# A change to a kernel

A Trainium2 kernel in raw Bass. Each change is traced through the code before it is run; then its result is given, and at the end why.

## The inputs

From the reference program:

~~~python
kernel_name = 'mk_seq_postln_d1_jaxref_r4_c37fb6'
~~~

The reference program's inputs, by name, type and shape:

~~~text
L0_attn_x: float32 [4, 2048, 256]
L0_attn_w_in: float32 [768, 256]
L0_attn_b_in: float32 [768]
L0_attn_w_out: float32 [256, 256]
L0_attn_b_out: float32 [256]
L0_attn_w1: float32 [1024, 256]
L0_attn_b1: float32 [1024]
L0_attn_w2: float32 [256, 1024]
L0_attn_b2: float32 [256]
L0_attn_ln1_g: float32 [256]
L0_attn_ln1_b: float32 [256]
L0_attn_ln2_g: float32 [256]
L0_attn_ln2_b: float32 [256]
L0_ffn_gate_W: float32 [8, 256]
L0_ffn_gate_b: float32 [8]
L0_ffn_wi_W: float32 [1024, 256]
L0_ffn_wi_b: float32 [1024]
L0_ffn_wo_W: float32 [256, 1024]
L0_ffn_wo_b: float32 [256]
L0_ffn_lora_A: float32 [8, 4, 256]
L0_ffn_lora_B: float32 [8, 1024, 4]
~~~

## The kernel

This version passes the check below. Parts that the changes do not touch are left out, as marked.

~~~python
from contextlib import ExitStack
import concourse.bass as bass
from concourse import mybir
F32 = mybir.dt.float32
F32R = mybir.dt.float32r
ALU = mybir.AluOpType
ACT = mybir.ActivationFunctionType
AX = mybir.AxisListType
P = 128
B, T, D = 4, 2048, 256
H, HD = 16, 16
STRIDE = 8
F = 1024
E, R = 8, 4
EPS = 1e-5
NT = T // P
KT = D // P
LAST = B - 1
FT = F // P
NQ = NT // STRIDE
QW = NQ * P
AT = 2
NA = NT // AT
AW = AT * P
XB = 4
CT = 4
NC = NT // CT
CW = CT * P
PAIRS = H // 2
PR = 2 * HD
VW = HD + 1
HROWS = 3 * HD
SROWS = HROWS + 2
HALF = P // 2
UNITS = 2 * NQ
PIECES = T // 512
MPP = NQ * PIECES
KK = NT // 2
STEPS_B = PAIRS * KK
SLOTS = 3
LEAD = MPP + MPP // 2
EARLY = LEAD
ER = E * R
UROWS = 3 * ER + 2
GW = 2 * (E + ER)
LAG = 2
RING = 3
ROWS = 3
NPICK = 12
FIRST, BIAS_AT, MEND, GROUPS = 6, 10, 14, 25
CHUNKS = [2, 3, 4, 5, 6, 7, 0, 1]
PLACE = {c: q for q, c in enumerate(CHUNKS)}
BLOCKS, PHASE = [], []
# ... lines 54 to 59 left out
    PHASE += [("attention", _b)] * len(_beside)
BLOCKS += [("F", B - 1, 3), ("M", B - 1, 0), ("F", B - 1, 2), ("F", B - 1, 0)]
PHASE += [("tail", B - 1)] * 4
BLOCK_OF = {s: k for k, s in enumerate(BLOCKS)}
ITEMS = FT * len(BLOCKS)
ROW_OF = [k % ROWS for k in range(len(BLOCKS) - 1)] + [(len(BLOCKS) - 3) % ROWS]
def blocks_of(what, b):
    return [k for k, s in enumerate(PHASE) if s == (what, b)]
def build_steps():
    steps = []
    put = steps.append
    pending = []
    def down(half):
        if len(pending) <= LAG:
            return
        i = pending[0]
        put(("dn", i, half))
        if half == 1:
            pending.pop(0)
            if i % FT == FT - 1:
                put(("sum", i // FT))
    def drain():
        while pending:
            i = pending.pop(0)
            put(("dn", i, 0))
            put(("dn", i, 1))
            if i % FT == FT - 1:
                put(("sum", i // FT))
    def piece(b, q, part):
        c = CHUNKS[q]
        if part == 0:
            if q + 1 < NA:
                put(("pb", b, CHUNKS[q + 1]))
            put(("pk", b, c))
            if q and CHUNKS[q - 1]:
                put(("stx", b, CHUNKS[q - 1]))
            elif q:
                put(("stq", b))
        elif part == 1:
            put(("pv", b, c, 0))
            put(("stk", b, c))
            if q + 2 < NA and (b or q != 2):
                put(("pa", b, CHUNKS[q + 2]))
            if c:
                put(("xc", b, c))
        else:
            if q + 1 < NA:
                put(("pt", b, CHUNKS[q + 1]))
            put(("pv", b, c, 1))
            put(("vx", b, c))
            if c == 0:
                put(("pq", b))
            if q and q + XB - 1 < NA:
                put(("ldx", b, CHUNKS[q + XB - 1]))
    def pieces(b):
        return [(b, q, part) for q in range(NA) for part in range(3)]
    def out_chain(b):
        return [[("ot", b, PAIRS - 1), ("os", b, PAIRS - 1)], [("ott", b)], [("opj", b)], [("stg", b)]]
    def after(k, f, at):
        if k < 0:
            return
        what = BLOCKS[k][0]
        if f == 2:
            put(("la", k))
        if what == "M" and f == at:
            put(("lb", k))
        if what == "F" and f in (3, 4):
            put(("lf", k, f - 3))
        if f == (at + 1 if what == "M" else 5):
            put(("st", k))
    def rows_in(k, f, at):
        if f == (3 if k == 1 else 0) and BLOCKS[k][0] == "M":
            put(("ld", k))
        if f == at and PHASE[k][0] != "tail" and k + 2 < len(BLOCKS) - 1 and BLOCKS[k + 2][0] == "F":
            put(("ld", k + 2))
    mine = [0]
    def mx(b):
        m = mine[0]
        if m < PAIRS * MPP:
            put(("mx", b, m // MPP, m % MPP))
            mine[0] += 1
            if m % MPP == MPP - 1:
                put(("ng", b, m // MPP))
    def projection(b):
        blocks = blocks_of("projection", b)
        todo = pieces(b)
        extra, weights = {}, {}
        if b == 0:
            k = blocks[0]
            now = {0: (5, 6, 7), 1: (8, 9)}
            for j in range(9):
                piece(*todo.pop(0))
                for g in now.get(j, ()):
                    put(("wt", g))
                for s in {5: [("l2a", k), ("bi", 0)], 6: [("l2b", k), ("bi", 1), ("tn", k, 0)], 7: [("tn", k, 1)],
                          8: [("pa", b, CHUNKS[4])]}.get(j, []):
                    put(s)
            weights = {0: (10, 11), 1: (12, 13)}
            for g in range(MEND, GROUPS):
                weights[2 + g - MEND] = (g,)
            share = [3, 2, 3, 2, 3, 2]
            twos = (10, 12, 14, 16, 17, 19)
        else:
            k = blocks[1]
            for j, s in enumerate(out_chain(b - 1)):
                extra.setdefault(j, []).extend(s)
            for j, s in {3: [("l2l", k)], 5: [("l2a", k)], 6: [("l2b", k)]}.items():
                extra.setdefault(j, []).extend(s)
            share = [2] * 7 + [4] + [2] * 4
            twos = (16, 17, 24, 25, 32, 33)
        n = FT * len(blocks)
        ended = None
        for j in range(n):
            i = FT * blocks[0] + j
            k, f = i // FT, i % FT
            ready = k + 1
            usual = BLOCKS[ready][0] if not (b and j < FT) else None
            now = [todo.pop(0) for _ in range(min(share[j] if j < len(share) else 0, len(todo)))]
            put(("up", i, 0))
            put(("up", i, 1))
            pending.append(i)
            if now:
                piece(*now.pop(0))
            for g in weights.get(j, ()):
                put(("wt", g))
            if usual == "F" and f == 7:
                put(("pi", ready))
            down(0)
            if usual == "M" and f == 7:
                put(("tn", ready, 1))
            if j == n - 1:
                put(("sc", b, 0, 0))
                mx(b)
            down(1)
            put(("ev", i))
            if b and j == 7:
                put(("tn", ready, 0))
            if now:
                piece(*now.pop(0))
            if b and j == 7:
                put(("tn", ready, 1))
            while now:
                piece(*now.pop(0))
            for s in extra.get(j, []):
                put(s)
            if usual == "M":
                for s in {0 if j >= FT else 2: [("l2l", ready)], 3: [("l2a", ready)], 4: [("l2b", ready)],
                          6: [("tn", ready, 0)]}.get(f, []):
                    put(s)
            elif usual == "F":
                for s in {2: [("tn", ready, 0)], 3: [("tn", ready, 1), ("xw", ready)], 4: [("ga", ready)],
                          5: [("pick", ready, 0), ("pick", ready, 1)], 6: [("pick", ready, 2), ("pick", ready, 3)]}.get(f, []):
                    put(s)
            after(k - 1, f, 5)
            rows_in(k, f, 7)
            if ended is None and not todo:
                ended = j
            if ended is not None:
                if j == ended + 1:
                    put(("stx", b, CHUNKS[-1]))
                if j in (ended + 2, ended + 4, ended + 10):
                    put(("kld", b, (ended + 2, ended + 4, ended + 10).index(j)))
                if j in twos:
                    mx(b)
                    mx(b)
                if j == n - 4:
                    put(("mt", b, 0))
                    put(("mtd", b, 0))
        assert mine[0] == EARLY + 1, mine
    def attention(b):
        blocks = blocks_of("attention", b)
        n = FT * len(blocks)
        def scores(s):
            put(("sc", b, s // KK, s % KK))
        def maxima(s):
            if mine[0] < s + LEAD + 1:
                mx(b)
        def weighted(s):
            if s >= 0:
                put(("at", b, s // KK, s % KK))
                if s % KK == KK - 1:
                    put(("or", b, s // KK))
        alone, late = [], []
        def turns(s):
            p, kk = s // KK, s % KK
            if p and kk == 1:
                alone.append([("ot", b, p - 1)])
            if kk == 4 and p + 1 < PAIRS:
                alone.insert(0, [("mt", b, p + 1), ("mtd", b, p + 1)])
        def turned_out(s, taken):
            if alone and (alone[0][0][0] == "mt" or len(blocks) == 2 or s % KK in (0, 7) or not taken):
                for one in alone.pop(0):
                    put(one)
                    if one[0] == "ot":
                        late.append(("os", *one[1:]))
                return True
            return taken
        def moves(s):
# ... lines 258 to 262 left out
            if b + 1 < B:
                if s == 6 * KK + 1:
                    for q in range(XB):
                        put(("ldx", b + 1, CHUNKS[q]))
                for at, one in ((53, ("pa", b + 1, CHUNKS[0])), (55, ("pb", b + 1, CHUNKS[0])), (58, ("pt", b + 1, CHUNKS[0])),
                                (60, ("pa", b + 1, CHUNKS[1]))):
                    if s == at:
                        put(one)
        def step(s):
            if s % 2 == 0:
                weighted(s - 2)
                weighted(s - 1)
            scores(s)
            maxima(s)
            turns(s)
            moves(s)
            while late:
                put(late.pop(0))
        s, hook = 1, []
        places = [(0, 2, 4, 7)] * 2 if len(blocks) == 2 else [(0, 2, 3, 7), (0, 1, 3, 7), (1, 2, 4, 7)]
        for quarter in range(4 * n):
# ... lines 284 to 302 left out
            elif part == 2:
                down(0)
                hook = dict(zip(at, ([("tn", ready, 0)], [("tn", ready, 1), ("xw", ready)], [("ga", ready)], [("pi", ready)]))).get(f, [])
                taken = bool(hook)
                if hook and hook[0][0] == "pi" and alone and alone[0][0][0] == "mt":
# ... lines 308 to 323 left out
    def tail(b):
        first, middle, third, last = blocks_of("tail", b)
        def items(k, extra, ended):
            for f in range(FT):
# ... lines 328 to 335 left out
                else:
                    put(("up", i, 1))
                    down(0)
                    if k == first and f == 7:
                        put(("tn", k + 1, 1))
                    down(1)
                put(("ev", i))
                for s in extra.get(f, []):
                    put(s)
                after(ended, f, 4)
        chain = out_chain(b)
        items(first, {0: [("l2l", middle)] + chain[0], 1: chain[1], 2: chain[2], 3: chain[3], 4: [("l2a", middle)],
                      5: [("ld", middle), ("l2b", middle)], 6: [("tn", middle, 0)]}, first - 1)
        items(middle, {0: [("ld", third)], 3: [("tn", third, 0)], 4: [("tn", third, 1), ("xw", third)], 5: [("ga", third)],
                       6: [("pick", third, 0), ("pick", third, 1)], 7: [("pick", third, 2), ("pick", third, 3)]}, first)
        items(third, {1: [("la", middle)], 3: [("lb", middle)], 4: [("tn", last, 0)], 5: [("tn", last, 1), ("xw", last)],
                      6: [("ga", last), ("pick", last, 0), ("pick", last, 1)], 7: [("pick", last, 2), ("pick", last, 3)]}, -1)
        items(last, {}, third)
# ... lines 354 to 359 left out
        for h in range(2):
            put(("fb", h))
    put(("ldx", 0, CHUNKS[0]))
    put(("lw", 0))
    put(("ldx", 0, CHUNKS[1]))
    put(("lw", 1))
    put(("ldx", 0, CHUNKS[2]))
    put(("ldx", 0, CHUNKS[3]))
    put(("lw", 2))
    put(("pa", 0, CHUNKS[0]))
    put(("pb", 0, CHUNKS[0]))
    put(("pt", 0, CHUNKS[0]))
    put(("pa", 0, CHUNKS[1]))
    put(("setup",))
    for b in range(B):
# ... lines 375 to 379 left out
STEPS = build_steps()
COUNT = {}
_kinds = {}
for _s in STEPS:
    _kinds[_s[0]] = _kinds.get(_s[0], 0) + 1
    assert _s not in COUNT, _s
    COUNT[_s] = _kinds[_s[0]]
def N(*step):
    return COUNT[step]
def before(*step):
    kind = [s for s in STEPS if s[0] == step[0]]
    return kind[COUNT[step] - 2]
LN, LN_STEPS = {}, []
for _s in STEPS:
    if _s[0] in ("l2a", "la"):
        LN[_s] = len(LN)
        LN_STEPS.append(_s)
NORMED, FINAL = {}, {}
for _s in STEPS:
    if _s[0] == "l2b" or (_s[0] == "lb" and BLOCKS[_s[1]][0] == "M"):
        NORMED[_s] = CT * (len(NORMED) + 1)
    elif _s[0] == "lf":
        FINAL[_s[1:]] = AT * (len(FINAL) + 1)
IN, MX, OUT, UP, DOWN, KQ = 3, 2, 4, 5, 6, 2
ALONE = ("tn", "ga", "pi", "mt", "ot", "ott", "opj")
def bank_of(k):
    if k < FIRST:
        return (2, 0, 1, 3, 4, 5)[k]
    if k < MEND:
        return OUT + k % 4 if k < BIAS_AT else DOWN + k % 2
    return OUT
BANK, EARLIER = {}, {}
_latest = {}
_beside = False
for _s in STEPS:
# ... lines 415 to 422 left out
    elif _w in ALONE:
        _banks = [UP if _beside else OUT]
    elif _w == "pt":
        _banks = [IN]
    elif _w in ("pk", "pq"):
        _banks = [KQ]
    elif _w == "pv":
        _banks = [_s[3]]
    elif _w == "mx":
# ... lines 432 to 448 left out
def at_first(b, c):
    return b == 0 and c // 2 == BLOCKS[0][2]
X1_STORE, XS_STORE, XLOAD = {}, {}, {}
_n, _m, _l = [0] * 2, [0] * XB, [0] * XB
for _s in STEPS:
    if _s[0] == "stx":
        if not at_first(*_s[1:]):
            _k = sum(_n) % 2
# ... lines 457 to 460 left out
        XS_STORE[_s[1:]] = (_k, 16 * _m[_k])
    if _s[0] == "ldx":
        _k = PLACE[_s[2]] % XB
        _l[_k] += 1
        XLOAD[_s[1:]] = (_k, 16 * _l[_k])
ROW_STORE, ROW_LOAD, ROW_FREE = {}, {}, {}
# ... lines 467 to 477 left out
KCP, KCP_AT = [0] * SLOTS, {}
# ... lines 479 to 483 left out
KCP = [_n // B for _n in KCP]
COLS, BIN_DONE, CVB = 1, 8, 15
A_SETUP = 25
def setup_groups():
    g = [("qk", k) for k in range(KT)] + [("wout", 0)] + [("vo", k) for k in range(KT)] + [("crow", 0)]
    g += [("upM", i) for i in range(4)] + [("dnM", i) for i in range(4)]
    g += [("dnF", i) for i in range(4)] + [("upF", i) for i in range(4)]
    g += [("ga", 0), ("bst", 0), ("bst", 1)]
    return g
SG = setup_groups()
assert len(SG) == GROUPS
def casts(k):
    return k + 1 + (2 <= k < 5)
def lows(k):
    if k < FIRST:
        return BIN_DONE + (1, 2, 5, 3, 4, 9)[k]
    return D_FIRST + min(k, GROUPS - 3) - FIRST + 1 + 9 * (k >= BIAS_AT) + 5 * (k >= GROUPS - 3)
D_FIRST = lows(FIRST - 1)
D_SETUP = lows(GROUPS - 1)
def attention_ffn_kernel(nc, x, w_in, b_in, w_out, b_out, w1, b1, w2, b2, ln1_g, ln1_b, ln2_g, ln2_b,
                         gate_W, gate_b, wi_W, wi_b, wo_W, wo_b, lora_A, lora_B, out):
    ctx = ExitStack()
    with ctx:
        top = [nc.sbuf_base]
        def place(name, shape, dt, at=None):
            size = 4
            for n in shape[1:]:
                size *= n
            size = -(-size // 32) * 32
            if at is None:
                at = -(-top[0] // 32) * 32
                top[0] = at + size
            return nc.alloc_sbuf_tensor_at(name, shape, dt, offset=at), at + size
        def keep(name, shape, dt=F32):
            return place(name, shape, dt)[0]
        def sem(name):
            return ctx.enter_context(nc.semaphore(name))
# ... lines 521 to 572 left out
        SLOT = 9216
# ... lines 574 to 590 left out
        def stage(at, limit, *items):
            tiles = []
            for name, shape in items:
                t, at = place(name, shape, F32, at)
                tiles.append(t)
            assert at <= limit, (items, at, limit)
            return tiles
# ... lines 598 to 606 left out
        ps = ctx.enter_context(nc.psum_tensor("ps", [P, 8, 512], F32))
        x1_d = nc.dram_tensor("x1_d", [B, P, NQ, STRIDE, D], F32, kind="Internal").ap()
        xs_d = nc.dram_tensor("xs_d", [B, P, NQ, STRIDE, D], F32, kind="Internal").ap()
        y_d = nc.dram_tensor("y_d", [B, P, NQ, STRIDE, D], F32, kind="Internal").ap()
        k_d = nc.dram_tensor("k_d", [H, HROWS, T], F32, kind="Internal").ap()
        q_d = nc.dram_tensor("q_d", [H, HROWS, QW], F32, kind="Internal").ap()
        ones_d = nc.dram_tensor("ones_d", [2, T], F32, kind="Internal").ap()
# ... lines 614 to 616 left out
        p_const, p_ident = sem("p_const"), sem("p_ident")
        d_setup, a_setup, pe_setup = sem("d_setup"), sem("a_setup"), sem("pe_setup")
        xld = [sem(f"xld{i}") for i in range(XB)]
        x1st = [sem(f"x1st{i}") for i in range(2)]
# ... lines 621 to 652 left out
        up_done, act_done, hi_done, lo_done = sem("up_done"), sem("act_done"), sem("hi_done"), sem("lo_done")
# ... lines 654 to 658 left out
        def rows_bc(v):
            return v.rearrange("(a d) -> a d", a=1).to_broadcast([P, v.shape[0]])
        def tiles_of(t):
            return t.rearrange("p (t j) d -> p t j d", t=2)
        def flat(t):
            return t.rearrange("p t d -> p (t d)")
        block = ctx.enter_context(nc.Block())
        @block.sync
        def _(sp):
# ... lines 668 to 691 left out
            def step(what, *a):
                b = a[0] if a else None
                if what == "lw":
                    load_weights(b)
                elif what == "ldx":
                    c = a[1]
                    q = PLACE[c]
                    if q >= XB:
                        k, n = XS_STORE[(b, CHUNKS[q - XB])]
                        sp.wait_ge(xsst[k], n)
                    elif b:
                        sp.wait_ge(score_done, N("sc", b - 1, 5, KK - 1))
                    k, n = XLOAD[(b, c)]
                    sp.dma_start(xin[k][:], x_v[b, :, :, c, :]).then_inc(xld[k], 16)
                elif what == "stk":
                    c = a[1]
                    n = N("pk", b, c)
                    sp.wait_ge(kh_done, KT * n)
                    sp.wait_ge(kl_done, KT * n)
# ... lines 711 to 718 left out
                elif what == "stq":
# ... lines 720 to 722 left out
                    for m in range(KT):
                        for blk, part in enumerate((0, 0, 1)):
                            sp.dma_start(q_d[PAIRS * m:PAIRS * (m + 1), HD * blk:HD * (blk + 1), :], qstage[m][:, part, :].bitcast(F32)).then_inc(stq, 16)
                elif what == "stx":
                    c = a[1]
                    if not at_first(b, c):
                        sp.wait_ge(x1_done, N("stx", b, c))
                        k, n = X1_STORE[(b, c)]
                        sp.dma_start(x1_d[b, :, :, c, :], x1o[k][:]).then_inc(x1st[k], 16)
                    sp.wait_ge(xs_done, N("stx", b, c))
                    k, n = XS_STORE[(b, c)]
                    sp.dma_start(xs_d[b, :, :, c, :], xin[k][:]).then_inc(xsst[k], 16)
                elif what == "kld":
                    p = a[1]
                    i = p % SLOTS
                    if p == 0:
                        n = N("pk", b, CHUNKS[-1])
                        for j in range(2):
                            sp.wait_ge(stw[j], 48 * KT * (n // 2))
                        sp.wait_ge(stq, 48 * KT * N("pq", b))
                        sp.wait_ge(vmm_done, N("vx", b, CHUNKS[-1]))
                        if b == 0:
                            sp.wait_ge(onesw, 16)
# ... lines 746 to 775 left out
                elif what == "l2l":
# ... lines 777 to 783 left out
                    m = N("l2l", a[0])
                    sp.wait_ge(turn_done, N("tn", before("l2a", a[0])[1], 1))
                    if m == 1:
                        sp.wait_ge(xs_done, 2)
# ... lines 788 to 833 left out
        def _(pool):
# ... lines 835 to 843 left out
            def step(what, *a):
                b = a[0] if a else None
                if what == "pa":
                    n = N("pa", b, a[1])
                    i = (n - 1) % 2
                    pool.wait_ge(avare_done, n)
                    nc.gpsimd.tensor_tensor(arstd[:, i, :], avare[:, i, :], mhalf[:, 0:AT], ALU.pow).then_inc(arstd_done, 1)
                elif what == "xc":
                    c = a[1]
                    n = N("xc", b, c)
                    x_c = xin[PLACE[c] % XB]
                    if n > 4:
# ... lines 856 to 860 left out
                    if n == 1:
                        pool.wait_ge(d_setup, D_FIRST)
                    x1 = tiles_of(x1in[:])[:, :, c % 2, :] if at_first(b, c) else x1o[(n - 1) % 2][:]
                    nc.gpsimd.tensor_tensor(x1, x_c[:], crow[:, None, :].to_broadcast([P, AT, D]), ALU.add
                                            ).then_inc(xc_done, 1)
                    pool.wait_ge(anorm_done, AT * N("pb", b, c))
                    pool.wait_ge(xc_done, n)
                    if n == 1:
                        pool.wait_ge(wload[11], 16)
                    nc.gpsimd.tensor_tensor(x_c[:], x_c[:], brow[:, None, :].to_broadcast([P, AT, D]), ALU.add).then_inc(xb_done, 1)
                elif what == "vx" and a[1]:
                    c = a[1]
                    n = N("xc", b, c)
                    x_c = xin[PLACE[c] % XB]
                    pool.wait_ge(x1_done, n)
# ... lines 876 to 890 left out
                elif what == "opj":
# ... lines 892 to 895 left out
                    nc.gpsimd.tensor_tensor(xg[:], xg[:], x1, ALU.add).then_inc(xsg_done, 1)
                elif what in ("l2a", "la"):
                    k = LN[(what, a[0])]
                    pool.wait_ge(vare_done, k + 1)
# ... lines 900 to 911 left out
                elif what == "xw":
                    if N("xw", a[0]) == 1:
                        pool.wait_ge(wload[12], 32)
                    pool.wait_ge(turn_done, N("tn", a[0], 1))
                    y = rows[ROW_OF[a[0]]]
                    nc.gpsimd.tensor_tensor(y[:], y[:], wob[:, None, :].to_broadcast([P, CT, D]), ALU.add).then_inc(xw_done, 1)
# ... lines 918 to 924 left out
        def _(act):
            def group(k):
# ... lines 927 to 934 left out
                    elif what == "qk":
                        act.wait_ge(d_setup, COLS)
                        nc.scalar.activation(wa[0][:, i, 0:512], bank, ACT.Copy, scale=cols[:, G1 + i:G1 + i + 1]
                                             ).then_inc(a_setup, 1)
# ... lines 939 to 956 left out
            def setup():
                for k in range(FIRST - 1):
                    group(k)
                act.wait_ge(d_setup, BIN_DONE)
            def step(what, *a):
                b = a[0] if a else None
                if what == "setup":
                    setup()
                elif what == "wt":
                    group(b)
                elif what == "pt":
                    n = N("pt", b, a[1])
                    act.wait_ge(ta_done, n)
                    if PLACE[a[1]] >= 2:
                        act.wait_ge(vmm_done, n - 2)
                    elif b and PLACE[a[1]] == 0:
                        act.wait_ge(score_done, N("sc", b - 1, 6, KK - 1))
                    nc.scalar.activation(xt[(n - 1) % 2][0][:].rearrange("p k n -> p (k n)"), ps[:, IN, :],
                                         ACT.Copy).then_inc(tah_done, 1)
                elif what == "pk":
                    n = N("pk", b, a[1])
                    i = (n - 1) % 2
                    act.wait_ge(kmm_done, n)
                    if n > 2:
                        act.wait_ge(stw[i], 48 * KT * ((n - 1) // 2))
                    if b and PLACE[a[1]] == 0:
                        act.wait_ge(score_done, N("sc", b - 1, PAIRS - 1, KK - 1))
                    for m in range(KT):
                        nc.scalar.activation(kst[i][:, m, :], ps[:, KQ, AW * m:AW * (m + 1)],
                                             ACT.Identity, bias=cols[:, BIN + KT + m:BIN + KT + m + 1]).then_inc(kh_done, 1)
                elif what == "vx":
                    c = a[1]
                    act.wait_ge(vmm_done, N("vx", b, c))
                    if b and PLACE[c] == 0:
                        act.wait_ge(av_done, N("at", b - 1, PAIRS - 1, KK - 1))
                    elif PLACE[c] == 0:
                        act.wait_ge(onesw, 16)
                    nc.scalar.activation(
                        vals[:, AT * c * H * VW:AT * (c + 1) * H * VW].rearrange("p (h v) -> p h v", v=VW)[:, :, 0:HD],
                        ps[:, 0:2, 0:D].rearrange("p t (h v) -> p t h v", v=HD), ACT.Copy).then_inc(vcp_done, 1)
                elif what == "pq":
                    n = N("pq", b)
                    act.wait_ge(qmm_done, n)
                    if b:
                        act.wait_ge(xsgst, 16 * b)
                        act.wait_ge(x1gst, 16 * b)
                    for m in range(KT):
                        nc.scalar.activation(qf[m][:], ps[:, KQ, QW * m:QW * (m + 1)], ACT.Identity, scale=float(HD) ** -0.5,
                                             bias=cols[:, QB + m:QB + m + 1]).then_inc(qf_done, 1)
                elif what == "mt":
                    n = N("mt", *a)
                    act.wait_ge(mturn_done, n)
                    if n > 1:
                        act.wait_ge(mcp, 32 * (n - 1))
                    nc.scalar.activation(mT[:], ps[0:2 * UNITS, BANK[(what, *a)], 0:P], ACT.Copy).then_inc(mt_done, 1)
                elif what == "ot":
                    n = N("ot", *a)
                    act.wait_ge(oturn_done, n)
                    if n > 1:
                        act.wait_ge(otok_done, NQ * (n - 1))
                    nc.scalar.activation(osum[:], ps[:, BANK[(what, *a)], 0:NQ * P].rearrange(
                        "p (t i e v) -> p t i e v", t=NQ, i=2, e=2)[:, :, :, :, 0:VW], ACT.Copy).then_inc(otc_done, 1)
                elif what == "sc":
                    n = N("sc", *a)
                    act.wait_ge(score_done, n)
                    if a[1:] == (0, 0):
                        act.wait_ge(turn_done, N("tn", BLOCK_OF[("M", b, 3)], 1))
                    elif a[1:] == (0, 1):
                        if b:
                            act.wait_ge(oproj_done, b)
                    else:
                        act.wait_ge(av_done, n - 2)
                    nc.scalar.activation(prob[(n - 1) % 2][:].rearrange("p e i q -> p (e i q)"),
                                         ps[:, 0:2, :].rearrange("p a n -> p (a n)"), ACT.Exp).then_inc(exp_done, 1)
                elif what == "tn":
                    k, part = a
                    act.wait_ge(turn_done, N("tn", k, part))
                    if k >= 2 and part == 0:
                        act.wait_ge(up_done, FT * (k - 1))
                    nc.scalar.activation(turned[k % 2][0][:, part, :], ps[:, BANK[(what, *a)], :], ACT.Copy).then_inc(turnh_done, 1)
                elif what == "ott":
                    act.wait_ge(ott_done, N("ott", b))
                    if b:
                        act.wait_ge(oproj_done, b)
                    act.wait_ge(av_done, N("at", b, PAIRS - 1, KK - 1))
                    nc.scalar.activation(ot[0][:].rearrange("p k q -> p (k q)"), ps[:, BANK[(what, *a)], :], ACT.Copy).then_inc(oth_done, 1)
                elif what == "ga":
                    n = N("ga", a[0])
                    act.wait_ge(gate_done, n)
                    if n > 1:
                        act.wait_ge(pick_done, NPICK * (n - 1))
                    nc.scalar.activation(gcopy[:], ps[:, BANK[(what, *a)], 0:CT * GW].rearrange("p (t g) -> p t g", t=CT), ACT.Copy
                                         ).then_inc(gatec_done, 1)
                elif what == "pi":
                    n = N("pi", a[0])
                    act.wait_ge(pickt_done, n)
                    if n > 1:
                        act.wait_ge(up_done, FT * (before("pi", a[0])[1] + 1))
                    nc.scalar.activation(ust[:], ps[0:UROWS, BANK[(what, *a)], :], ACT.Copy).then_inc(ust_done, 1)
                elif what == "up" and a[1] == 1:
                    i = a[0]
                    act.wait_ge(up_done, i + 1)
                    if i >= 2:
                        act.wait_ge(lo_done, i - 1)
                    if BLOCKS[i // FT][0] == "M":
                        f = i % FT
                        nc.scalar.activation(gel[i % 2][:], ps[:, UP, :], ACT.Gelu, bias=cols[:, B1C + f:B1C + f + 1]).then_inc(act_done, 1)
                    else:
                        nc.scalar.activation(gel[i % 2][:], ps[:, UP, :], ACT.Relu).then_inc(act_done, 1)
                elif what == "ev":
                    i = a[0]
                    act.wait_ge(act_done, i + 1)
                    if i >= RING:
                        act.wait_ge(down_done, i - RING + 1)
                    nc.scalar.activation(hid[i % RING][0][:], gel[i % 2][:], ACT.Copy).then_inc(hi_done, 1)
            for s in STEPS:
                step(*s)
        @block.vector
        def _(dve):
            chain = [0]
            def link(ins, hold=True):
                chain[0] += 1
                ins.then_inc(d_setup, 1)
                if hold:
                    dve.wait_ge(d_setup, chain[0])
            def setup():
                dve.wait_ge(p_ident, 2)
                dve.wait_ge(vturn, 1)
                link(nc.vector.tensor_copy(cols[:, 0:18], ps[:, 7, 0:18]))
                assert chain[0] == COLS
                dve.wait_ge(wload[0], 16)
                dve.wait_ge(wload[2], 32)
                for m in range(6):
                    link(nc.vector.tensor_tensor_reduce(out=junk[:], in0=nwin[:, m, :], in1=lnb[:, 0, :], scale=1.0, scalar=0.0,
                                                        op0=ALU.mult, op1=ALU.add, accum_out=cols[:, BINS + m:BINS + m + 1]))
                link(nc.vector.tensor_tensor(cols[:, BIN:BIN + 6], cols[:, BIN:BIN + 6], cols[:, BINS:BINS + 6], ALU.add))
                assert chain[0] == BIN_DONE
                for k in (0, 1, 3, 4, 2):
                    group(k)
                dve.wait_ge(p_const, 2 + E)
                for k in range(KT):
                    link(nc.vector.tensor_scalar(cvb[:, k, :], vals[:, 0:P], cols[:, BIN + 4 + k:BIN + 5 + k], None, ALU.mult))
                assert chain[0] == CVB
                link(nc.vector.tensor_scalar(cols[:, QB:QB + KT], cols[:, BIN:BIN + KT], float(HD) ** -0.5, None, ALU.mult))
            def biases(half):
                if half == 0:
                    dve.wait_ge(wload[4], 16)
                    dve.wait_ge(wload[10], 16)
                for m in range(4 * half, 4 * half + 4):
                    link(nc.vector.tensor_tensor_reduce(out=junk[:], in0=nw1[:, m, :], in1=lnb[:, 1, :], scale=1.0, scalar=0.0,
                                                        op0=ALU.mult, op1=ALU.add, accum_out=cols[:, B1S + m:B1S + m + 1]))
                if half == 1:
                    link(nc.vector.tensor_tensor(cols[:, B1C:B1C + FT], cols[:, B1C:B1C + FT], cols[:, B1S:B1S + FT], ALU.add))
            def lora():
                dve.wait_ge(wload[9], 32)
                src = nlb[:].rearrange("p e m r -> p m e r")
                def third(i):
                    return lbs[:, :, ER * i:ER * i + ER].rearrange("p m (e r) -> p m e r", r=R)
                link(nc.vector.tensor_copy(third(0).bitcast(F32R), src))
                link(nc.vector.tensor_copy(lbs[:, :, ER:2 * ER], lbs[:, :, 0:ER]))
                link(nc.vector.tensor_tensor(third(2).bitcast(F32R), src, third(0), ALU.subtract))
                link(nc.vector.tensor_copy(lbs[:, :, 3 * ER].bitcast(F32R), wibc[:]))
                link(nc.vector.tensor_tensor(lbs[:, :, 3 * ER + 1].bitcast(F32R), wibc[:], lbs[:, :, 3 * ER], ALU.subtract))
            def group(k):
                what, i = SG[k]
                if what == "bst":
                    return
                dve.wait_ge(pe_setup, k + 1)
                dve.wait_ge(a_setup, casts(k))
                bank = ps[:, bank_of(k), :]
                if what == "crow":
                    link(nc.vector.tensor_tensor(crow[:], bank[:, 0:D], boutr[:], ALU.add), False)
                elif what == "wout":
                    link(nc.vector.tensor_tensor(wo[1][:].rearrange("p k d -> p (k d)"), bank,
                                                 wo[0][:].rearrange("p k d -> p (k d)"), ALU.subtract), False)
                elif what in ("qk", "vo"):
                    o = 0 if what == "qk" else 512
                    link(nc.vector.scalar_tensor_tensor(out=wa[1][:, i, o:o + 512], in0=bank, scalar=cols[:, G1 + i:G1 + i + 1],
                                                        in1=wa[0][:, i, o:o + 512], op0=ALU.mult, op1=ALU.subtract), False)
                elif what == "upM":
                    kt, o = i // 2, 512 * (i % 2)
                    link(nc.vector.scalar_tensor_tensor(out=wup["M"][1][:, kt, o:o + 512], in0=bank,
                                                        scalar=cols[:, G2 + kt:G2 + kt + 1], in1=wup["M"][0][:, kt, o:o + 512],
                                                        op0=ALU.mult, op1=ALU.subtract), False)
                elif what == "upF":
                    kt, o = i // 2, 512 * (i % 2)
                    link(nc.vector.tensor_tensor(wup["F"][1][:, kt, o:o + 512], bank, wup["F"][0][:, kt, o:o + 512],
                                                 ALU.subtract), False)
                elif what in ("dnM", "dnF"):
                    w = wdn[what[2]]
                    link(nc.vector.tensor_tensor(w[1][:, 2 * i:2 * i + 2, :].rearrange("p k d -> p (k d)"), bank,
                                                 w[0][:, 2 * i:2 * i + 2, :].rearrange("p k d -> p (k d)"), ALU.subtract), False)
                elif what == "ga":
# ... lines 1150 to 1152 left out
                    lora()
                assert chain[0] == lows(k), (k, chain[0], lows(k))
            def ln_a(k, y):
                j = k % 2
# ... lines 1157 to 1159 left out
                if k >= 2:
# ... lines 1161 to 1163 left out
                    else:
                        dve.wait_ge(norm_done, NORMED[("l2b" if what == "l2a" else "lb", blk)])
                for i in range(CT):
                    nc.vector.bn_aggr(mv[:, j, i, :], stats[:, j, i, :]).then_inc(aggr_done, 1)
# ... lines 1168 to 1171 left out
            def ln_b(k, y):
                j = k % 2
                dve.wait_ge(rstd_done, k + 1)
                for i in range(CT):
                    nc.vector.tensor_scalar(y[:, i, :], y[:, i, :], mv[:, j, i, 0:1], rstd[:, j, i:i + 1],
                                            ALU.subtract, ALU.mult).then_inc(norm_done, 1)
# ... lines 1178 to 1184 left out
                def then(ins, steps=steps):
                    ins.then_inc(pick_done, 1)
                    steps[0] = steps[0] + 1
                    dve.wait_ge(pick_done, steps[0])
# ... lines 1189 to 1209 left out
            def step(what, *a):
# ... lines 1211 to 1213 left out
                elif what == "wt":
                    group(b)
                elif what == "bi":
                    biases(b)
                elif what == "pa":
                    c = a[1]
                    n = N("pa", b, c)
                    i = (n - 1) % 2
                    k, v = XLOAD[(b, c)]
# ... lines 1223 to 1229 left out
                    nc.vector.tensor_scalar(avare[:, i, :], amv[:, i, :, 1], EPS, None, ALU.add).then_inc(avare_done, 1)
                elif what == "pb":
                    c = a[1]
                    n = N("pb", b, c)
                    i = (n - 1) % 2
                    dve.wait_ge(arstd_done, n)
                    if n > 1:
                        dve.wait_ge(ta_done, n - 1)
                    for t in range(AT):
                        nc.vector.tensor_scalar(xn[t][:], xin[PLACE[c] % XB][:, t, :], amv[:, i, t, 0:1], arstd[:, i, t:t + 1],
                                                ALU.subtract, ALU.mult).then_inc(anorm_done, 1)
                elif what == "pt":
                    n = N("pt", b, a[1])
                    t = xt[(n - 1) % 2]
                    dve.wait_ge(tah_done, n)
                    nc.vector.tensor_tensor(t[1][:].rearrange("p k n -> p (k n)"), ps[:, IN, :],
                                            t[0][:].rearrange("p k n -> p (k n)"), ALU.subtract).then_inc(tal_done, 1)
                elif what == "pk":
                    n = N("pk", b, a[1])
                    i = (n - 1) % 2
                    for m in range(KT):
                        dve.wait_ge(kh_done, KT * n)
                        nc.vector.scalar_tensor_tensor(
                            out=kst[i][:, KT + m, :], in0=ps[:, KQ, AW * m:AW * (m + 1)],
                            scalar=cols[:, BIN + KT + m:BIN + KT + m + 1], in1=kst[i][:, m, :],
                            op0=ALU.add, op1=ALU.subtract).then_inc(kl_done, 1)
                elif what == "vx" and a[1]:
                    c = a[1]
                    n = N("xc", b, c)
                    x1 = tiles_of(x1in[:])[:, :, c % 2, :] if at_first(b, c) else x1o[(n - 1) % 2][:]
                    dve.wait_ge(xc_done, n)
                    dve.wait_ge(vcp_done, N("vx", b, c))
                    nc.vector.tensor_tensor(x1, x1, ps[:, 0:2, D:2 * D], ALU.add).then_inc(x1_done, 1)
                elif what == "pq":
# ... lines 1264 to 1322 left out
                elif what == "opj":
# ... lines 1324 to 1326 left out
                    nc.vector.tensor_tensor(x1, x1g[:], ps[:, BANK[(what, *a)], :].rearrange("p (t d) -> p t d", t=NQ), ALU.add
                                            ).then_inc(x1g_done, 1)
                elif what == "l2a":
                    if a[0]:
                        dve.wait_ge(x1ld, 16 * N("l2l", *a))
                    else:
                        dve.wait_ge(x1_done, 2)
                    if PHASE[a[0]][0] == "tail":
                        dve.wait_ge(x1g_done, N("opj", LAST))
                    ln_a(LN[("l2a", *a)], x1in)
                elif what == "l2b":
                    if a[0] == 0:
                        dve.wait_ge(xs_done, 2)
                    if PHASE[a[0]][0] == "tail":
                        dve.wait_ge(xsg_done, N("opj", LAST))
                    ln_b(LN[("l2a", *a)], x1in)
                elif what == "tn":
                    k, part = a
                    dve.wait_ge(turnh_done, N("tn", k, part))
                    nc.vector.tensor_tensor(turned[k % 2][1][:, part, :], ps[:, BANK[(what, *a)], :], turned[k % 2][0][:, part, :],
                                            ALU.subtract).then_inc(turnl_done, 1)
# ... lines 1348 to 1393 left out
        def _(pe):
            mm = nc.tensor.matmul
            def three(o, l, r, start, stop):
                mm(o, l[0], r[0], start=start, stop=False, skip_group_check=True)
                mm(o, l[0], r[1], start=False, stop=False, skip_group_check=True)
                return mm(o, l[1], r[0], start=False, stop=stop, skip_group_check=True)
            def group(k):
# ... lines 1401 to 1404 left out
                    def turn(col, src, rows=P, n=P):
                        return nc.tensor.transpose(o[0:n, col:col + rows], src, ident[0:rows, 0:rows])
# ... lines 1407 to 1421 left out
                    elif what == "crow":
                        pe.wait_ge(d_setup, CVB)
                        for m in range(KT):
                            last = mm(o[:, 0:D], cvb[:, m, :], wof[:, m, :], start=m == 0, stop=m == 1)
# ... lines 1426 to 1441 left out
                    elif what == "bst":
                        pe.wait_ge(d_setup, lows(GROUPS - 3))
                        for m in range(4):
                            last = turn(P * m, lbs[:, 4 * i + m, :], n=UROWS)
                    last.then_inc(pe_setup, 1)
            def setup():
                pe.wait_ge(wload[3], 64)
                pe.wait_ge(p_ident, 2)
                nc.tensor.transpose(ps[:, 7, 0:18], vecs[:], ident[0:18, 0:18]).then_inc(vturn, 1)
                for k in range(FIRST - 1):
                    group(k)
            def bank_free(*s):
                for what, *a in EARLIER.get(s, []):
                    if what == "wt":
                        pe.wait_ge(a_setup, casts(a[0]))
                        pe.wait_ge(d_setup, lows(a[0]))
                    elif what == "pt":
                        pe.wait_ge(tal_done, N(what, *a))
                    elif what == "pk":
                        pe.wait_ge(kl_done, KT * N(what, *a))
                    elif what == "pq":
                        pe.wait_ge(qf_done, KT * N(what, *a))
                    elif what == "pv":
                        pe.wait_ge(vcp_done, N("vx", a[0], a[1]))
                        if a[1]:
                            pe.wait_ge(x1_done, N("xc", a[0], a[1]))
                    elif what == "mx":
                        pe.wait_ge(maxr_done, N(what, *a))
# ... lines 1470 to 1475 left out
                    elif what == "dn":
                        pe.wait_ge(sum_done, 2 * (a[0] // FT) + a[1] + 1)
                    elif what == "tn":
                        pe.wait_ge(turnl_done, N(what, *a))
                    elif what == "mt":
# ... lines 1481 to 1491 left out
            def step(what, *a):
# ... lines 1493 to 1497 left out
                if what == "wt":
                    if FIRST <= b < BIAS_AT and bank_of(b) < FIRST:
                        pe.wait_ge(d_setup, lows(bank_of(b)))
                    group(b)
                    return
                bank = BANK.get((what, *a))
                if what == "pt":
                    n = N("pt", b, a[1])
                    pe.wait_ge(anorm_done, AT * n)
                    for k in range(KT):
                        for i in range(AT):
                            last = nc.tensor.transpose(ps[:, IN, AW * k + P * i:AW * k + P * i + P], xn[i][:, P * k:P * k + P], ident[:])
                    last.then_inc(ta_done, 1)
                elif what == "pk":
                    n = N("pk", b, a[1])
                    t = xt[(n - 1) % 2]
                    if n == 1:
                        pe.wait_ge(a_setup, casts(1))
                        pe.wait_ge(d_setup, lows(1))
                    pe.wait_ge(tal_done, n)
                    for m in range(KT):
# ... lines 1519 to 1521 left out
                    last.then_inc(kmm_done, 1)
                elif what == "pv":
                    c, i = a[1:]
                    t = xt[(N("pk", b, c) - 1) % 2]
                    if N("pv", b, c, i) == 1:
                        pe.wait_ge(a_setup, casts(4))
                        pe.wait_ge(d_setup, lows(2))
                    n = 2 * D if c else D
                    for k in range(KT):
# ... lines 1531 to 1534 left out
                elif what == "pq":
                    t = xt[(N("pk", b, 0) - 1) % 2]
                    for m in range(KT):
                        for k in range(KT):
# ... lines 1539 to 1588 left out
                elif what == "opj":
# ... lines 1590 to 1595 left out
                    last.then_inc(oproj_done, 1)
                elif what == "tn":
                    k, part = a
                    if BLOCKS[k][0] == "M":
                        y = x1in
                        pe.wait_ge(norm_done, NORMED[("l2b", k)])
                    elif k in ROW_LOAD:
                        i, v = ROW_LOAD[k]
# ... lines 1604 to 1611 left out
                elif what == "ga":
                    k = a[0]
                    if N("ga", k) == 1:
                        pe.wait_ge(a_setup, A_SETUP)
                        pe.wait_ge(d_setup, D_SETUP)
                    pe.wait_ge(turnl_done, N("tn", k, 1))
                    t = turned[k % 2]
                    for i in range(CT):
# ... lines 1620 to 1629 left out
                elif what == "up":
# ... lines 1631 to 1633 left out
                    if a == (0, 0):
                        pe.wait_ge(a_setup, casts(BIAS_AT - 1))
                        pe.wait_ge(d_setup, lows(BIAS_AT - 1))
                    if f == 0:
                        pe.wait_ge(turnl_done, N("tn", blk, k))
                    last = three(ps[:, UP, :], [t[:, k, P * f:P * f + P] for t in wup[w]], [t[:, k, :] for t in turned[blk % 2]],
                                 k == 0, w == "M" and k == KT - 1)
# ... lines 1641 to 1657 left out
_INS = ["L0_attn_x", "L0_attn_w_in", "L0_attn_b_in", "L0_attn_w_out", "L0_attn_b_out", "L0_attn_w1", "L0_attn_b1",
# ... lines 1659 to 1661 left out
def kernel(**inputs):
# ... lines 1663 to 1667 left out
    for name in _INS:
        a = _np.ascontiguousarray(inputs[name])
        arrays[f"in_{name}"] = a
        args.append(nc.dram_tensor(f"in_{name}", a.shape, mybir.dt.from_np(a.dtype), kind="ExternalInput").ap())
    args.append(nc.dram_tensor("out_0", (B, T, D), F32, kind="ExternalOutput").ap())
# ... lines 1673 to 1676 left out
~~~

## The check

Each version is built for the chip and then run in the instruction-level simulator with its race detector on. The run must end, and the outputs must be finite and agree with the reference within bounds. A version can fail by a data race, a semaphore race, a deadlock, NaN or inf, wrong values, a read of memory that it has not written, or a refusal by the build. The simulator fills memory that was never written with NaN and refuses most reads of bytes that still belong to an earlier tile. The race detector takes semaphore waits and drains, with what follows from them, as order. Queue order serves between TensorE's matmuls and transposes, except in the row-tile case below; on another engine it does not order a compute instruction's write after an earlier compute instruction's read, whatever the distance. It also counts as data races, when nothing orders them, two engines on one PSUM bank and 32-partition quadrant, reads included; two matmuls from different row tiles of one tiling mode into one bank and quadrant; and two Pool instructions in which different Q7 cores both read or both write the same 16 partitions, the cores being counted from each operand's start partition. A wait on an engine's compute instruction covers its earlier compute instructions. Most reads of SBUF or PSUM bytes last written under another tensor's name are refused, padding included.

## Change 1, to the kernel above

~~~diff
--- before.py
+++ after.py
@@ -147,13 +147,17 @@
         if b == 0:
             k = blocks[0]
             now = {0: (5, 6, 7), 1: (8, 9)}
-            for j in range(9):
+            for j in range(5):
                 piece(*todo.pop(0))
                 for g in now.get(j, ()):
                     put(("wt", g))
-                for s in {5: [("l2a", k), ("bi", 0)], 6: [("l2b", k), ("bi", 1), ("tn", k, 0)], 7: [("tn", k, 1)],
-                          8: [("pa", b, CHUNKS[4])]}.get(j, []):
-                    put(s)
+            del todo[:4]
+            c, d = CHUNKS[1], CHUNKS[2]
+            for s in (("pt", b, d), ("pb", b, CHUNKS[3]), ("pv", b, c, 1), ("vx", b, c), ("ldx", b, CHUNKS[4]), ("l2a", k),
+                      ("pk", b, d), ("stx", b, c), ("pv", b, d, 0), ("stk", b, d), ("pt", b, CHUNKS[3]), ("xc", b, d),
+                      ("l2b", k), ("pv", b, d, 1), ("vx", b, d), ("ldx", b, CHUNKS[5]), ("tn", k, 0), ("tn", k, 1),
+                      ("bi", 0), ("bi", 1), ("pa", b, CHUNKS[4])):
+                put(s)
             weights = {0: (10, 11), 1: (12, 13)}
             for g in range(MEND, GROUPS):
                 weights[2 + g - MEND] = (g,)
~~~

### Trace

1. The single hunk, in the projection prelude for `b == 0`.
 - `range(9)` becomes `range(5)`, and `del todo[:4]` drops the four pieces no longer emitted by the loop.
 - `c, d = CHUNKS[1], CHUNKS[2]` gives 3 and 4.
 - A literal list replaces pieces 5 to 8 with their side steps. It touches banks IN, KQ, 0 and 1, `xn`, `xt`, `xin`, `x1in`, `cols`, and the step order on PE, ACT and DVE. No new buffer or semaphore appears.

2. Same set of steps? Old j=5: `pt 4, pv 3 1, vx 3, ldx 6, l2a, bi 0`. Old j=6: `pb 5, pk 4, stx 3, l2b, bi 1, tn 0`. Old j=7: `pv 4 0, stk 4, xc 4, tn 1`. Old j=8: `pt 5, pv 4 1, vx 4, ldx 7, pa 6`. The new list holds exactly these 21 steps, each once. Within each kind the order is unchanged, so every `N(...)` value is unchanged. `todo` starts the main loop at (0, 3, 0), as formerly.

3. Can the earlier `pb 5` block? DVE waits `arstd_done` 4, which comes from Pool's `pa 5`, emitted at j=4. It also waits `ta_done` 3, from `pt 4` on PE, which is emitted just before and needs `pb 4` from j=3. The wait also protects `xn`, since `pt 4` has read it. No cycle.

4. `pt 4` and `pt 5`: ACT waits `vmm_done` at n-2, so 1 for n=3 and 2 for n=4. The second needs `pv 3 1`, which PE issues before `pt 5`. `xt` slots are 0 and 1. `pk 4` and `pv 4` read slot 0 while `pt 5` fills slot 1. Bank 3 is reused under `tal_done`, through `bank_free`. This holds.

5. Layer norm: DVE `l2a` waits `x1_done` 2, produced by `vx 3` earlier in DVE order, which needs `xc_done` 2 and `vcp_done`; both producers precede. Pool serves `vx 3`, then `l2a`, then `xc 4`. `l2b` waits `xs_done` 2 from Pool's `vx 3` and `rstd_done` 1 from Pool's `l2a`. The turns wait `norm_done`. Pool's `xc 4` waits `anorm_done` for `pb 4`, already met. No deadlock here.

6. `d_setup` count: `bi 0` gives 4 links, `bi 1` gives 5, total 9. They still fall after `wt 9` and before `wt 10`, which is emitted at j=0 of the main loop. `lows(k)` adds 9 for k >= 10, so the assertion holds.

7. The moved `bi` pair: who waits for its result? `bi 1` ends with a write of `cols[:, B1C:B1C + FT]`. The reader is ACT's `up` part 1: `ACT.Gelu, bias=cols[:, B1C + f:B1C + f + 1]`. Block 0 is type M, since it takes `l2a` and `tn` reads `x1in`, so item 0 runs Gelu with f=0.
 ACT waits only `up_done` 1 there; for i=0 the `lo_done` wait is absent.
 PE's `up` waits `d_setup` at `lows(9)` = D_FIRST + 4, which stops before the nine bias links, and `turnl_done` for `tn` 0 and 1.

8. Is the order carried some other way? In the old list DVE ran `bi 0`, `bi 1`, then `tn k 0`, so `turnl_done` covered the biases. In the new list DVE runs `tn k 0`, `tn k 1`, then `bi 0`, `bi 1`. `turnl_done` now fires before them.
 After the turns, ACT goes from `tn k 1` straight to `up (0, 1)`; `bi` and `pa` have no ACT part. ACT's `wt 10` follows that Gelu. The listed `pa 6` is consumed through `pb 6`, which is emitted after `up (0, 1)`. `bank_free` waits on bank users, and `bi` owns no bank. Lines 1631 to 1633 of PE's `up` are left out; no printed wait reaches D_FIRST + 13 before item 0's Gelu.

9. Does timing hide it? Nine held DVE instructions follow `tn k 1`, while PE needs only six matmuls before Gelu. The Trainium skill's architecture overview says engines are parallel and synchronize only through semaphores. The bias column can therefore be read before or during its update. Its old contents are finite values from the `vecs` transpose, so wrong values could accompany it, but the detector flags the unordered pair itself.

10. Weighing: slots, counts and waits of the other moves close. The unordered pair is DVE's final `bi 1` write of `cols` B1C against ACT's Gelu bias read at item 0, open on every schedule the printed lines allow. A data race is forecast to be met first, ahead of wrong values.

Verdict before the run: it fails with a data race (chance of passing: 4 in 100).

### Result

The version failed with a data race.

~~~text
RaceCondition: Single-core race (core 0)
WRITE(gel0_105) without proper synchronization with prior op WRITE(junk_150) which is DVE instruction #90, but this WRITE is only synchronized with DVE instructions through #83.
Prior Instruction I-5628 : DVE TENSOR_TENSOR_REDUCE wait:S[d_setup]>=24 out=[dt.float32@junk_150_set:[[256, 128], [1, 256]], dt.float32@cols_69_set+27:[[64, 128], [1, 1]]] in=[dt.float32@nw1_142_set+768:[[2048, 128], [1, 256]], dt.float32@lnb_143_set+256:[[512, 128], [1, 256]], 0, 1] isa_opcode=174 verify=True op_name=TENSOR_TENSOR_REDUCE rd1_en=True subdim=0 shape=CustomDveShape.TTSS imm2=0.0 row=1 perf_max=0 stateful=False 
Current Instruction I-2403 : ACT Activation wait:S[up_done]>=1 out=[dt.float32@gel0_105_set:[[512, 128], [1, 512]]] in=[dt.float32@ps_set+2560:[[4096, 128], [1, 512]], dt.float32@cols_69_set+10:[[64, 128], [1, 1]], 1, 0] func=ActivationFunctionType.Gelu  update:S[act_done]++1
Current Instruction Traceback:
  File 
~~~

## Trying a fix

Steps 7 and 8 found the missing order, but the message shows it on another pair: ACT's Gelu writes gel0_105 while the prior DVE write is junk_150, so the two names likely share bytes. The offset nw1_142+768 is m=3 and `lows(9)` is 21, so the wait for 24 marks the fourth link of `bi 0`. DVE is covered only through #83, while that write is #90. The line placing `("bi", 0), ("bi", 1)` after both turns set it off: `turnl_done`, then PE's `up_done`, no longer carry the biases to ACT. The repair must finish the junk writes, and the `cols` write of `bi 1`, before item 0's Gelu. Putting both steps just before `("tn", k, 0)` restores that chain for both buffers and keeps every piece where the change put it.

~~~diff
--- before.py
+++ after.py
@@ -156,6 +156,6 @@
             for s in (("pt", b, d), ("pb", b, CHUNKS[3]), ("pv", b, c, 1), ("vx", b, c), ("ldx", b, CHUNKS[4]), ("l2a", k),
                       ("pk", b, d), ("stx", b, c), ("pv", b, d, 0), ("stk", b, d), ("pt", b, CHUNKS[3]), ("xc", b, d),
-                      ("l2b", k), ("pv", b, d, 1), ("vx", b, d), ("ldx", b, CHUNKS[5]), ("tn", k, 0), ("tn", k, 1),
-                      ("bi", 0), ("bi", 1), ("pa", b, CHUNKS[4])):
+                      ("l2b", k), ("pv", b, d, 1), ("vx", b, d), ("ldx", b, CHUNKS[5]), ("bi", 0), ("bi", 1),
+                      ("tn", k, 0), ("tn", k, 1), ("pa", b, CHUNKS[4])):
                 put(s)
             weights = {0: (10, 11), 1: (12, 13)}
~~~

DVE now ends both bias steps before the subtraction that raises `turnl_done`. PE's `up` waits for it and ACT waits for `up_done`, so the Gelu is ordered after the junk and `cols` writes. The nine links still lie between groups 9 and 10, and the bias waits on loads add no cycle. The remaining risk is staging memory shared with a buffer in a left-out line, since `bi 0` now follows `l2b`; the failing run read that half later still without refusal. Chance of passing: 88 in 100.

The patched version passed the check.

The pass confirms that ending both `bi` steps before the turns orders the reported pair and leaves no other fault that the check finds; the patched version was not run on a chip. This cures the fault. It gives up the change's placing of the biases behind the turns, so DVE's part of the turns and item 0's matmuls now wait for nine held links that only the Gelu needs. A `d_setup` wait in ACT's `up` at item 0 is another place. That `gel` and `junk` share bytes rests on left-out placement lines.

## Why change 1 failed

Before the change DVE held on every bias link ahead of both turns, so the path from the turns through PE to ACT carried the biases too.

A chip could be harmed too: the Trainium skill's architecture page says engines synchronize only through semaphores, and the Gelu could use unfinished biases or have `gel[0]` overwritten by `junk`. That was not run.

The trace in hindsight. Steps 7 and 8 decided it, and their count of PE's wait and the nine links after it holds.

Step 9's "the detector flags the unordered pair itself" did not come about for the bias pair, which is unordered but was not the pair reported. Step 10's "The unordered pair is DVE's final `bi 1` write" picks out the same unreported pair as if it were the only one. The trace never considered `junk`; its overlap with `gel[0]` lies in left-out lines. Step 1's list of what the hunk touches is incomplete: among others it omits `junk`, which `biases` writes, and the bank of the `tn` turns, which is `OUT` or `UP`.

Step 8 rested partly on left-out lines of PE's `up`. The result settles that no wait there covered the reported write. The bias read is a second unordered access from the same cause; the patched version orders it too, since `bi 1` also ends before the turns.

To carry over. When a step is moved behind the instruction whose semaphore used to cover it, find every consumer that relied on that cover. Check its scratch output, here `junk`, for shared bytes as well as its results.
